# Grouped attention stage: waits at the first unit of each head group, and the base count of the `added` semaphore

A Trainium2 kernel in raw Bass, reviewed for correctness before it was run.

## The reference

~~~python
import numpy as np
import jax
import jax.numpy as jnp
def _softmax(x, axis=-1):
    return jax.nn.softmax(x, axis=axis)
def _gelu(x):
    return jax.nn.gelu(x, approximate=True)
def _silu(x):
    return jax.nn.silu(x)
def _sigmoid(x):
    return jax.nn.sigmoid(x)
def _layernorm(x, axis=-1, eps=1e-05):
    m = jnp.mean(x, axis=axis, keepdims=True)
    v = jnp.var(x, axis=axis, keepdims=True)
    return (x - m) / jnp.sqrt(v + eps)
def _scatter_add(tgt, idx, src, axis=0):
    return tgt.at[idx].add(src)
def _segment_sum(src, seg, n):
    return jax.ops.segment_sum(src, seg, n)
kernel_name = 'mk_decoder_preln_d1_seqx_r4_7b4e37'
def setup_inputs(seed: int=0):
    np.random.seed(seed)
    _w = jnp.asarray
    def _rec_inputs():
        import jax
        import jax.numpy as jnp
        _rk = jax.random.key(seed)
        x = -0.000125 + 0.9999 * jax.random.normal(jax.random.fold_in(_rk, 1), (2, 512, 1024), jnp.float32)
        _lenS = 512 - jax.random.randint(jax.random.fold_in(_rk, 7), (2,), 0, max(1, 512 // 4) + 1, jnp.int32)
        _lenS2 = 1024 - jax.random.randint(jax.random.fold_in(_rk, 8), (2,), 0, max(1, 1024 // 4) + 1, jnp.int32)
        _ctx_4096P = jax.random.normal(jax.random.fold_in(_rk, 11), (2, 16, 1024), jnp.float32)
        _ctx_4096c = jax.random.dirichlet(jax.random.fold_in(_rk, 511), 0.3 * jnp.ones((16,), jnp.float32), (2, 1024))
        _ctx_4096t = jnp.einsum('bsk,bkd->bsd', _ctx_4096c, _ctx_4096P)
        _ctx_4096t = _ctx_4096t * jax.lax.rsqrt(jnp.mean(jnp.square(_ctx_4096t)) + 1e-12) * 0.953939
        ctx_4096 = -5.72187e-05 + 0.999849 * (_ctx_4096t + 0.3 * jax.random.normal(jax.random.fold_in(_rk, 611), (2, 1024, 1024), jnp.float32))
        return (x, ctx_4096)
    x, ctx_4096 = _rec_inputs()
    def _L0_attn_setup():
        import jax, jax.numpy as jnp
        import numpy as np
        NUM_HEADS = 32
        NUM_KV_HEADS = 8
        HEAD_DIM = 128
        ROPE_THETA = 10000.0
        def _rope_cos_sin(seq_len, head_dim, dtype):
            inv_freq = 1.0 / ROPE_THETA ** (jnp.arange(0, head_dim, 2, dtype=jnp.float32) / head_dim)
            t = jnp.arange(seq_len, dtype=jnp.float32)
            freqs = jnp.outer(t, inv_freq)
            emb = jnp.concatenate([freqs, freqs], axis=-1)
            return (jnp.cos(emb).astype(dtype), jnp.sin(emb).astype(dtype))
        def _rotate_half(x):
            h = x.shape[-1] // 2
            return jnp.concatenate([-x[..., h:], x[..., :h]], axis=-1)
        def _apply_rope(x, cos, sin):
            return x * cos[None, None] + _rotate_half(x) * sin[None, None]
        key = jax.random.key(seed)
        ks = jax.random.split(key, 5)
        B, S, H = (1, 512, 1024)
        return {'hidden_states': jax.random.normal(ks[0], (B, S, H), dtype=jnp.float32), 'Wq': jax.random.normal(ks[1], (H, NUM_HEADS * HEAD_DIM), dtype=jnp.float32) * 0.02, 'Wk': jax.random.normal(ks[2], (H, NUM_KV_HEADS * HEAD_DIM), dtype=jnp.float32) * 0.02, 'Wv': jax.random.normal(ks[3], (H, NUM_KV_HEADS * HEAD_DIM), dtype=jnp.float32) * 0.02, 'Wo': jax.random.normal(ks[4], (NUM_HEADS * HEAD_DIM, H), dtype=jnp.float32) * 0.02}
    _L0_attn_all = _L0_attn_setup()
    _L0_attn_in = {k: v for k, v in _L0_attn_all.items() if k in ('Wq', 'Wk', 'Wv', 'Wo')}
    del _L0_attn_all
    def _L0_xattn_setup():
        import jax, jax.numpy as jnp
        import numpy as np
        QMIN = 0.0
        QMAX = 255.0
        def fake_quant(x, scale, zp):
            s = scale.reshape(())
            z = zp.reshape(())
            q = jnp.clip(jnp.round(x / s + z), QMIN, QMAX)
            return (q - z) * s
        key = jax.random.key(seed)
        k1, k2 = jax.random.split(key)
        B, M, K, N = (4, 512, 1024, 1024)
        x1 = jax.random.normal(k1, (B, M, K), dtype=jnp.float32)
        x2 = jax.random.normal(k2, (B, K, N), dtype=jnp.float32)
        x1_scale = jnp.full((1,), 8.0 / 255.0, dtype=jnp.float32)
        x1_zp = jnp.full((1,), 128.0, dtype=jnp.float32)
        x2_scale = jnp.full((1,), 8.0 / 255.0, dtype=jnp.float32)
        x2_zp = jnp.full((1,), 128.0, dtype=jnp.float32)
        return {'x1': x1, 'x2': x2, 'x1_scale': x1_scale, 'x1_zp': x1_zp, 'x2_scale': x2_scale, 'x2_zp': x2_zp}
    _L0_xattn_all = _L0_xattn_setup()
    _L0_xattn_in = {k: v for k, v in _L0_xattn_all.items() if k in ('x1_scale', 'x1_zp', 'x2_scale', 'x2_zp')}
    del _L0_xattn_all
    def _L0_ffn_setup():
        import jax, jax.numpy as jnp
        import numpy as np
        IN_F = 1024
        OUT_F = 1024
        RANK = 8
        NUM_EXPERTS = 64
        TOP_K = 16
        ROUTER_DIM = 16
        ALPHA = 32
        SCALING = ALPHA / TOP_K
        BOTTLENECK = NUM_EXPERTS * RANK
        key = jax.random.key(seed)
        ks = jax.random.split(key, 5)
        x = jax.random.normal(ks[0], (4, 1024, IN_F), dtype=jnp.float32)
        bound_a = float(np.sqrt(6.0 / IN_F))
        A_w = jax.random.uniform(ks[1], (BOTTLENECK, IN_F), jnp.float32, -bound_a, bound_a)
        B_w = jax.random.normal(ks[2], (OUT_F, BOTTLENECK), dtype=jnp.float32) * 0.02
        Wq_w = jax.random.normal(ks[3], (ROUTER_DIM, IN_F), dtype=jnp.float32) * 0.02
        keys = jax.random.normal(ks[4], (NUM_EXPERTS, ROUTER_DIM), dtype=jnp.float32) * 0.01
        return {'x': x, 'A_w': A_w, 'B_w': B_w, 'Wq_w': Wq_w, 'keys': keys}
    _L0_ffn_all = _L0_ffn_setup()
    _L0_ffn_in = {k: v for k, v in _L0_ffn_all.items() if k in ('A_w', 'B_w', 'Wq_w', 'keys')}
    del _L0_ffn_all
    return {'x': x, 'ctx_4096': ctx_4096, 'L0_attn_Wq': _L0_attn_in['Wq'], 'L0_attn_Wk': _L0_attn_in['Wk'], 'L0_attn_Wv': _L0_attn_in['Wv'], 'L0_attn_Wo': _L0_attn_in['Wo'], 'L0_xattn_x1_scale': _L0_xattn_in['x1_scale'], 'L0_xattn_x1_zp': _L0_xattn_in['x1_zp'], 'L0_xattn_x2_scale': _L0_xattn_in['x2_scale'], 'L0_xattn_x2_zp': _L0_xattn_in['x2_zp'], 'L0_ffn_A_w': _L0_ffn_in['A_w'], 'L0_ffn_B_w': _L0_ffn_in['B_w'], 'L0_ffn_Wq_w': _L0_ffn_in['Wq_w'], 'L0_ffn_keys': _L0_ffn_in['keys']}
def reference(x, ctx_4096, L0_attn_Wq, L0_attn_Wk, L0_attn_Wv, L0_attn_Wo, L0_xattn_x1_scale, L0_xattn_x1_zp, L0_xattn_x2_scale, L0_xattn_x2_zp, L0_ffn_A_w, L0_ffn_B_w, L0_ffn_Wq_w, L0_ffn_keys):
    import jax
    import jax.numpy as jnp
    def _L0_attn_ref(hidden_states, Wq, Wk, Wv, Wo):
        import jax, jax.numpy as jnp
        import numpy as np
        NUM_HEADS = 32
        NUM_KV_HEADS = 8
        HEAD_DIM = 128
        ROPE_THETA = 10000.0
        def _rope_cos_sin(seq_len, head_dim, dtype):
            inv_freq = 1.0 / ROPE_THETA ** (jnp.arange(0, head_dim, 2, dtype=jnp.float32) / head_dim)
            t = jnp.arange(seq_len, dtype=jnp.float32)
            freqs = jnp.outer(t, inv_freq)
            emb = jnp.concatenate([freqs, freqs], axis=-1)
            return (jnp.cos(emb).astype(dtype), jnp.sin(emb).astype(dtype))
        def _rotate_half(x):
            h = x.shape[-1] // 2
            return jnp.concatenate([-x[..., h:], x[..., :h]], axis=-1)
        def _apply_rope(x, cos, sin):
            return x * cos[None, None] + _rotate_half(x) * sin[None, None]
        B, S, H = hidden_states.shape
        nh, nkv, hd = (NUM_HEADS, NUM_KV_HEADS, HEAD_DIM)
        groups = nh // nkv
        q = (hidden_states @ Wq).reshape(B, S, nh, hd).transpose(0, 2, 1, 3)
        k = (hidden_states @ Wk).reshape(B, S, nkv, hd).transpose(0, 2, 1, 3)
        v = (hidden_states @ Wv).reshape(B, S, nkv, hd).transpose(0, 2, 1, 3)
        cos, sin = _rope_cos_sin(S, hd, q.dtype)
        q = _apply_rope(q, cos, sin)
        k = _apply_rope(k, cos, sin)
        k = jnp.repeat(k, groups, axis=1)
        v = jnp.repeat(v, groups, axis=1)
        scale = 1.0 / jnp.sqrt(jnp.asarray(hd, dtype=q.dtype))
        logits = jnp.einsum('bhqd,bhkd->bhqk', q, k) * scale
        causal = jnp.tril(jnp.ones((S, S), dtype=bool))
        neg = jnp.asarray(jnp.finfo(logits.dtype).min, dtype=logits.dtype)
        logits = jnp.where(causal[None, None], logits, neg)
        attn = jax.nn.softmax(logits.astype(jnp.float32), axis=-1).astype(q.dtype)
        out = jnp.einsum('bhqk,bhkd->bhqd', attn, v)
        out = out.transpose(0, 2, 1, 3).reshape(B, S, nh * hd)
        return out @ Wo
    def _L0_xattn_ref(x1, x2, x1_scale, x1_zp, x2_scale, x2_zp):
        import jax, jax.numpy as jnp
        import numpy as np
        QMIN = 0.0
        QMAX = 255.0
        def fake_quant(x, scale, zp):
            s = scale.reshape(())
            z = zp.reshape(())
            q = jnp.clip(jnp.round(x / s + z), QMIN, QMAX)
            return (q - z) * s
        q1 = fake_quant(x1, x1_scale, x1_zp)
        q2 = fake_quant(x2, x2_scale, x2_zp)
        return jnp.matmul(q1, q2)
    def _L0_ffn_ref(x, A_w, B_w, Wq_w, keys):
        import jax, jax.numpy as jnp
        import numpy as np
        IN_F = 1024
        OUT_F = 1024
        RANK = 8
        NUM_EXPERTS = 64
        TOP_K = 16
        ROUTER_DIM = 16
        ALPHA = 32
        SCALING = ALPHA / TOP_K
        BOTTLENECK = NUM_EXPERTS * RANK
        q = jnp.einsum('bsd,rd->bsr', x, Wq_w)
        scores = jnp.einsum('bsr,er->bse', q, keys)
        top_vals, top_idx = jax.lax.top_k(scores, TOP_K)
        top_w = jax.nn.softmax(top_vals, axis=-1)
        gate = jnp.sum(jax.nn.one_hot(top_idx, NUM_EXPERTS, dtype=top_w.dtype) * top_w[..., None], axis=-2)
        z = jnp.einsum('bsd,nd->bsn', x, A_w)
        z = z.reshape(*z.shape[:-1], NUM_EXPERTS, RANK)
        z_gated = (z * gate[..., None]).reshape(*z.shape[:-2], BOTTLENECK)
        out = jnp.einsum('bsn,on->bso', z_gated, B_w) * SCALING
        return out
    x = x + _L0_attn_ref(_layernorm(x, axis=-1), L0_attn_Wq, L0_attn_Wk, L0_attn_Wv, L0_attn_Wo)
    x = x + _L0_xattn_ref(_layernorm(x, axis=-1), ctx_4096, L0_xattn_x1_scale, L0_xattn_x1_zp, L0_xattn_x2_scale, L0_xattn_x2_zp)
    x = x + _L0_ffn_ref(_layernorm(x, axis=-1), L0_ffn_A_w, L0_ffn_B_w, L0_ffn_Wq_w, L0_ffn_keys)
    return x
_drawn_inputs = setup_inputs
def setup_inputs(seed=0):
    import zlib
    import numpy as np
    out = dict(_drawn_inputs(seed))
    spreads = {}
    factors = {'L0_ffn_A_w': 8.0, 'L0_ffn_B_w': 8.0, 'L0_ffn_Wq_w': 8.0, 'L0_ffn_keys': 8.0}
    for name, (base, spread) in spreads.items():
        noise = np.random.default_rng([zlib.crc32(name.encode()), seed]).standard_normal(out[name].shape)
        drawn = base * np.exp(spread * noise) if base else spread * noise
        out[name] = jnp.asarray(drawn.astype(out[name].dtype))
    for name, factor in factors.items():
        out[name] = (out[name] * factor).astype(out[name].dtype)
    return out
~~~

## The kernel before

This version passed the check below.

Parts that the change does not touch are left out, as marked.

~~~python
from contextlib import ExitStack
import numpy as np
import concourse.bass as bass
from concourse import mybir
BACC = {"dynamic_dma_scratch_size": 2048}
P = 128
ALU = mybir.AluOpType
ACT = mybir.ActivationFunctionType
AX = mybir.AxisListType
F32 = mybir.dt.float32
F32R = mybir.dt.float32r
BF16 = mybir.dt.bfloat16
HEAD = 128
GROUPS = 8
HPG = 4
ROPE_THETA = 10000.0
EPS = 1e-5
EXPERTS, RANK, TOP_K, ROUTER = 64, 8, 16, 16
SCALING = 32 / TOP_K
MAGIC = 1.5 * 2.0 ** 23
MIDDLE = 128.0
NEVER = -3.0e38
MASKED = -1.0e30
BODY = ["Q1", "Q2", "Q3", "Q0'", "K'", "V'", "A0", "A1", "B0", "B1"]
LAST = ["Q1", "Q2", "Q3", "A0", "A1", "B0", "B1"]
FIRST = ["Q0'", "K'", "V'"]
PLACE = dict(zip(BODY, [2, 0, 1, 2, 0, 1, 2, 0, 1, 0]))
PIECES = 28
ROPED = 10
SCORE_AT = {3: (0, 0), 2: (1, 0), 1: (2, 0), 0: (1, 384)}
PROB_AT = {3: 0, 2: 512, 1: 896, 0: 1152}
TILE_ORDER = (3, 2, 0, 1)
TILES_NEEDED = (1, 3, 3, 4)
KEYS_AT = {0: 0, 1: 512, 3: 896, 2: 1024}
CHUNKS = ((0, (0,)), (512, (1, 3)), (1024, (2,)))
CHUNK_WIDTH = (512, 512, 256)
def build(nc, x, ctx_in, Wq, Wk, Wv, Wo, x1s, x1z, x2s, x2z, A_w, B_w, Wr, keys, cos_in, sin_in, out,
          stages=3):
    NB, S, D = x.shape
    KT = D // P
    TT = NB * S // P
    TPB = TT // NB
    H = S
    x_t = x.rearrange("b (t p) d -> (b t) p d", p=P)
    out_t = out.rearrange("b (t p) d -> (b t) p d", p=P)
    def hold(es):
        def sb(name, shape, dt):
            return es.enter_context(nc.sbuf_tensor(name, shape, dt))
        def ps(name, shape, dt):
            return es.enter_context(nc.psum_tensor(name, shape, dt))
        def sem(name):
            return es.enter_context(nc.semaphore(name))
# ... lines 53 to 110 left out
def attention(nc, held, es, x_t, Wq, Wk, Wv, Wo, cos_in, sin_in,
              resid, ident, identb, stats, moments, rstd, lnw, KT, TT, TPB, H):
    sb, psum, sem = held
    SCALE = float(HEAD) ** -0.5
    D = KT * P
# ... lines 116 to 144 left out
    piece_done = sem("piece_done")
    added = sem("added")
    rope_parts, rope_sum, rope_hi, rope_done = (sem("rope_parts"), sem("rope_sum"), sem("rope_hi"),
                                                sem("rope_done"))
    v_staged, v_turned, v_hi, v_done = sem("v_staged"), sem("v_turned"), sem("v_hi"), sem("v_done")
    score_done = sem("score_done")
    peak_done, shift_done = sem("peak_done"), sem("shift_done")
    exp_done = sem("exp_done")
    inv_done, prob_done = sem("inv_done"), sem("prob_done")
    turn_done, pT_hi, pT_lo = sem("turn_done"), sem("pT_hi"), sem("pT_lo")
    mix_done, o_hi, o_lo = sem("mix_done"), sem("o_hi"), sem("o_lo")
    def as32(ap):
        return ap.bitcast(F32)
    def o_place(h):
        return HPG if h == 0 else h
    def number(g, name, last):
        return len(FIRST) + len(BODY) * g + (LAST if last else BODY).index(name)
    def first_wo(last):
        return 6 if last else 12
    def freed(g, name, last):
        base = 6 + PIECES * g
        w = base + first_wo(last)
        return {"Q1": base, "Q2": base, "Q3": base, "Q0'": base + 2, "K'": base + 4, "V'": base + 6,
                "A0": base + (2 if last else 8), "A1": base + (4 if last else 10),
                "B0": base + (6 if last else 12), "B1": w + TT}[name]
    def source(g, name):
        if name[0] in "QKV":
            w, col = {"Q": (Wq, HPG), "K": (Wk, 1), "V": (Wv, 1)}[name[0]]
            head = g + 1 if name.endswith("'") else g
            head = head * col + (int(name[1]) if name[0] == "Q" else 0)
            return (w[:, bass.ds(head * HEAD, HEAD)].rearrange("(k p) c -> p k c", p=P), KT)
        half, pair = "AB".index(name[0]), int(name[1])
# ... lines 177 to 201 left out
    def _(pool):
# ... lines 203 to 206 left out
                                pattern=[[-1, P]], channel_multiplier=1).then_inc(ident_made, 1)
        nc.gpsimd.affine_select(out=maskb[:], in_=maskb[:], compare_op=ALU.is_ge, fill=MASKED, base=0,
                                pattern=[[-1, P]], channel_multiplier=1).then_inc(ident_made, 1)
        pool.wait_ge(ident_made, 2)
        nc.gpsimd.tensor_copy(identb[:], ident[:]).then_inc(ident_made, 1)
        def split(n, name, slot):
            pool.wait_ge(block_hi, n + 1)
            nc.gpsimd.tensor_tensor(ring[1][:, PLACE[name], :], raw[:, slot, :],
                                    as32(ring[0][:, PLACE[name], :]), ALU.subtract).then_inc(block_lo, 1)
        def rope_add(n):
            pool.wait_ge(rope_parts, n + 1)
            nc.gpsimd.tensor_tensor(rope[:, 0, :], rope[:, 0, :], rope[:, 1, :], ALU.add).then_inc(rope_sum, 1)
        def body(g, last):
            def sp(name):
                if last:
                    n = number(g, name, True)
                    split(n, name, n % 2)
                else:
                    i = BODY.index(name)
                    split(g * len(BODY) + (3 + i), name, (3 + i) % 2)
            rb = g * ROPED + 4
            sp("Q2")
            rope_add(rb)
            sp("Q3")
            rope_add(rb + 1)
            sp("A0" if last else "Q0'")
            rope_add(rb + 2)
            rope_add(rb + 3)
            sp("A1" if last else "K'")
            rope_add(rb + 4)
            rope_add(rb + 5)
            sp("B0" if last else "V'")
            if last:
                sp("B1")
                return
            rope_add(rb + 6)
            rope_add(rb + 7)
            sp("A0")
            rope_add(rb + 8)
            sp("A1")
            rope_add(rb + 9)
            sp("B0")
            sp("B1")
            split(g * len(BODY) + 13, "Q1", 1)
        split(0, "Q0'", 0)
        split(1, "K'", 1)
        split(2, "V'", 0)
        rope_add(0)
        rope_add(1)
        split(3, "Q1", 1)
        rope_add(2)
        rope_add(3)
        with pool.Fori(0, GROUPS - 1) as g:
            body(g, False)
        body(GROUPS - 1, True)
    @block.scalar
    def _(act):
        def root(h):
            act.wait_ge(var_ready, h + 1)
            nc.scalar.activation(lnw[:, 1, h * TPB:(h + 1) * TPB], lnw[:, 0, h * TPB:(h + 1) * TPB],
                                 ACT.Sqrt).then_inc(root_ready, 1)
        root(0)
        for n in range(2 * TT):
            if n == TT - 2:
                root(1)
            t, k0 = n // 2, 4 * (n % 2)
            act.wait_ge(ln_turned, n + 1)
            nc.scalar.copy(xn[0][:, k0:k0 + 4, t * P:(t + 1) * P],
                           ln_bank(score, turned, n)).then_inc(ln_hi, 1)
        def split(n, name, slot, uses, free):
            act.wait_ge(raw_in[slot], uses)
            if free is not None:
                act.wait_ge(piece_done, free)
            nc.scalar.copy(ring[0][:, PLACE[name], :], raw[:, slot, :]).then_inc(block_hi, 1)
        def rope_high(n, dst):
            act.wait_ge(rope_sum, n + 1)
            nc.scalar.copy(dst, rope[:, 0, :]).then_inc(rope_hi, 1)
        def v_high(n, b):
            act.wait_ge(v_turned, n + 1)
            nc.scalar.copy(vv[0][:, b, :, :], turned[:, b, :].rearrange("p (j c) -> p j c", c=HEAD)).then_inc(v_hi, 1)
        def body(g, last):
            def sp(name):
                if last:
                    n = number(g, name, True)
                    split(n, name, n % 2, 16 * (n // 2 + 1), freed(g, name, True))
                else:
                    i = BODY.index(name)
                    slot = (3 + i) % 2
                    split(None, name, slot, g * (16 * len(BODY) // 2) + 16 * ((3 + i) // 2 + 1),
                          freed(g, name, False))
            rb = g * ROPED + 4
            ub = g * 8
            def probs_high(u):
                for c in range(3):
                    act.wait_ge(turn_done, ub * 3 + (3 * u + c + 1))
                    if c == 0:
                        act.wait_ge(mix_done, ub + u)
                    nc.scalar.copy(pT[0][:, CHUNKS[c][0]:CHUNKS[c][0] + CHUNK_WIDTH[c]],
                                   turned_chunk(turned, mixed, c)).then_inc(pT_hi, 1)
            def exps(u):
                act.wait_ge(shift_done, ub + (u + 1))
                act.wait_ge(turn_done, ub * 3 + 3 * u)
                for i in TILE_ORDER:
                    w = P * (i + 1)
                    s, c = SCORE_AT[i]
                    nc.scalar.activation(prob[:, PROB_AT[i]:PROB_AT[i] + w], score[:, s, c:c + w], ACT.Exp,
                                         bias=shift[:, i:i + 1], scale=SCALE,
                                         accum_out=total[:, i:i + 1]).then_inc(exp_done, 1)
            def out_high(u):
                act.wait_ge(mix_done, ub + (u + 1))
                nc.scalar.copy(qo[0][:, o_place(u // 2), u % 2, :], mixed[:]).then_inc(o_hi, 1)
            for u in range(8):
                if u > 0:
                    probs_high(u - 1)
                    if u < 7 or not last:
                        h = u - 1
                        rope_high(rb + h, qo[0][:, (h // 2 + 1) % HPG, h % 2, :])
                exps_first = {0: "Q2", 1: "Q3"}
                if u in exps_first:
                    sp(exps_first[u])
                elif not last and u in (2, 4, 6):
                    sp({2: "Q0'", 4: "K'", 6: "V'"}[u])
                elif last and u in (2, 4, 6):
                    sp({2: "A0", 4: "A1", 6: "B0"}[u])
                exps(u)
                if u > 0:
                    out_high(u - 1)
            probs_high(7)
            if last:
                out_high(7)
                sp("B1")
                return
            rope_high(rb + 7, qo[0][:, 0, 1, :])
            sp("A0")
            rope_high(rb + 8, kT[0][:, 0, :])
            out_high(7)
            sp("A1")
            rope_high(rb + 9, kT[0][:, 1, :])
            sp("B0")
            v_high(g * 2 + 2, 0)
            v_high(g * 2 + 3, 1)
            sp("B1")
            split(None, "Q1", 1, g * (16 * len(BODY) // 2) + 16 * 7, 6 + PIECES * g + 12 + TT)
        split(0, "Q0'", 0, 16, None)
        split(1, "K'", 1, 16, None)
        split(2, "V'", 0, 32, None)
        rope_high(0, qo[0][:, 0, 0, :])
        rope_high(1, qo[0][:, 0, 1, :])
        split(3, "Q1", 1, 32, 2)
        rope_high(2, kT[0][:, 0, :])
        rope_high(3, kT[0][:, 1, :])
        v_high(0, 0)
        v_high(1, 1)
        with act.Fori(0, GROUPS - 1) as g:
            body(g, False)
        body(GROUPS - 1, True)
    @block.vector
    def _(dve):
        link = Links(dve, dve_link)
        def stage(t):
            return prob[:, 0:D] if t % 2 == 0 else rope[:, :, :].rearrange("p a c -> p (a c)")
        def ln_low(n):
            t, k0 = n // 2, 4 * (n % 2)
            dve.wait_ge(ln_hi, n + 1)
            nc.vector.tensor_tensor(xn[1][:, k0:k0 + 4, t * P:(t + 1) * P], ln_bank(score, turned, n),
                                    as32(xn[0][:, k0:k0 + 4, t * P:(t + 1) * P]), ALU.subtract).then_inc(ln_lo, 1)
        for h in range(2):
            ts = slice(h * TPB, (h + 1) * TPB)
            for t in range(h * TPB, (h + 1) * TPB):
                dve.wait_ge(x_in[t], 16)
                row_stats(nc, resid, stats, moments, t, link)
            row_scale_in(nc, moments, lnw, ts, var_ready)
            dve.wait_ge(root_ready, h + 1)
            row_scale_out(nc, lnw, rstd, ts, link)
            for t in range(h * TPB, (h + 1) * TPB):
                if t >= 2:
                    dve.wait_ge(ln_turned, 2 * t - 2)
                nc.vector.tensor_scalar(stage(t), resid[:, t, :], moments[:, t, 0:1], rstd[:, t:t + 1],
                                        ALU.subtract, ALU.mult).then_inc(ln_out, 1)
                if t >= 1:
                    ln_low(2 * t - 2)
                    ln_low(2 * t - 1)
        ln_low(2 * TT - 2)
        ln_low(2 * TT - 1)
        dve.wait_ge(tables_in, 32)
        def rope_products(m, n):
            b = bank[m[1]]
            if not isinstance(n, int) or n > 0:
                dve.wait_ge(rope_done, n)
            dve.wait_ge(piece_done, m[0] + 1)
            nc.vector.tensor_tensor(rope[:, 0, :], b[:], cos[:], ALU.mult)
            nc.vector.tensor_tensor(rope[0:64, 1, :], b[64:128, :], sin[64:128, :], ALU.mult)
            (nc.vector.tensor_tensor(rope[64:128, 1, :], b[0:64, :], sin[0:64, :], ALU.mult)
             .then_inc(rope_parts, 1))
        def rope_low(n, hi, lo):
            dve.wait_ge(rope_hi, n + 1)
            nc.vector.tensor_tensor(lo, rope[:, 0, :], as32(hi), ALU.subtract).then_inc(rope_done, 1)
        def v_stage(m, n, b):
            dve.wait_ge(rope_done, n)
            dve.wait_ge(piece_done, m[0] + 1)
            nc.vector.tensor_copy(rope[:, b, :], bank[m[1]][:]).then_inc(v_staged, 1)
        def v_low(n, b):
            dve.wait_ge(v_hi, n + 1)
            nc.vector.tensor_tensor(vv[1][:, b, :, :], turned[:, b, :].rearrange("p (j c) -> p j c", c=HEAD),
                                    as32(vv[0][:, b, :, :]), ALU.subtract).then_inc(v_done, 1)
        def body(g, last):
            rb, ub = g * ROPED + 4, g * 8
            mb = 6 + PIECES * g if isinstance(g, int) else g * PIECES + 6
            def m(j):
                return mb + j, j % 2
            def probs_low(u):
                for c in range(3):
                    sl = slice(CHUNKS[c][0], CHUNKS[c][0] + CHUNK_WIDTH[c])
                    dve.wait_ge(pT_hi, ub * 3 + (3 * u + c + 1))
                    nc.vector.tensor_tensor(pT[1][:, sl], turned_chunk(turned, mixed, c), as32(pT[0][:, sl]),
                                            ALU.subtract).then_inc(pT_lo, 1)
            def peaks(u):
                for n, i in enumerate(TILE_ORDER):
                    w = P * (i + 1)
                    s, c = SCORE_AT[i]
                    dve.wait_ge(score_done, ub * 4 + (4 * u + TILES_NEEDED[n]))
                    ins = nc.vector.reduce_max(peak[:, i:i + 1], score[:, s, c:c + w], AX.X)
                ins.then_inc(peak_done, 1)
                dve.wait_ge(peak_done, ub + (u + 1))
                nc.vector.tensor_scalar(shift[:], peak[:], -SCALE, None, ALU.mult).then_inc(shift_done, 1)
            def normalise(u):
                dve.wait_ge(exp_done, ub * 4 + (4 * u + 4))
                nc.vector.reciprocal(inv[:], total[:]).then_inc(inv_done, 1)
                dve.wait_ge(inv_done, ub + (u + 1))
                for i in TILE_ORDER:
                    sl = slice(PROB_AT[i], PROB_AT[i] + P * (i + 1))
                    ins = nc.vector.tensor_scalar(prob[:, sl], prob[:, sl], inv[:, i:i + 1], None, ALU.mult)
                ins.then_inc(prob_done, 1)
            def out_low(u):
                dve.wait_ge(o_hi, ub + (u + 1))
                nc.vector.tensor_tensor(qo[1][:, o_place(u // 2), u % 2, :], mixed[:],
                                        as32(qo[0][:, o_place(u // 2), u % 2, :]), ALU.subtract).then_inc(o_lo, 1)
            def add_piece(j, t, half):
                dve.wait_ge(piece_done, mb + (j + 1))
                sl = slice(half * 512, half * 512 + 512)
                nc.vector.tensor_tensor(resid[:, t, sl], bank[j % 2][:], resid[:, t, sl], ALU.add).then_inc(added, 1)
            def q_slot(h):
                return (h // 2 + 1) % HPG, h % 2
            for u in range(8):
                if u > 0:
                    probs_low(u - 1)
                peaks(u)
                if u > 0 and (u < 7 or not last):
                    s, b = q_slot(u - 1)
                    rope_low(rb + (u - 1), qo[0][:, s, b, :], qo[1][:, s, b, :])
                normalise(u)
                if u > 0:
                    out_low(u - 1)
                if u < 6 or not last:
                    rope_products(m(u), rb + u)
            probs_low(7)
            if last:
                out_low(7)
            else:
                rope_low(rb + 7, qo[0][:, 0, 1, :], qo[1][:, 0, 1, :])
                rope_products(m(8), rb + 8)
                out_low(7)
                rope_low(rb + 8, kT[0][:, 0, :], kT[1][:, 0, :])
                rope_products(m(9), rb + 9)
                rope_low(rb + 9, kT[0][:, 1, :], kT[1][:, 1, :])
                v_stage(m(10), rb + 10, 0)
                v_stage(m(11), rb + 10, 1)
                v_low(g * 2 + 2, 0)
            w = first_wo(last)
            for half in range(2):
                for t in range(TT):
                    add_piece(w + half * TT + t, t, half)
                    if half == 0 and t == 0 and not last:
                        v_low(g * 2 + 3, 1)
        rope_products((0, 0), 0)
        rope_low(0, qo[0][:, 0, 0, :], qo[1][:, 0, 0, :])
        rope_products((1, 1), 1)
        rope_low(1, qo[0][:, 0, 1, :], qo[1][:, 0, 1, :])
        rope_products((2, 0), 2)
        rope_low(2, kT[0][:, 0, :], kT[1][:, 0, :])
        rope_products((3, 1), 3)
        rope_low(3, kT[0][:, 1, :], kT[1][:, 1, :])
        v_stage((4, 0), 4, 0)
        v_stage((5, 1), 4, 1)
        v_low(0, 0)
        v_low(1, 1)
        with dve.Fori(0, GROUPS - 1) as g:
            body(g, False)
        body(GROUPS - 1, True)
    @block.tensor
    def _(pe):
        PASSES = ((0, 0), (0, 1), (1, 0))
        pe.wait_ge(ident_made, 3)
        for n in range(2 * TT):
            t, k0 = n // 2, 4 * (n % 2)
            if n % 2 == 0:
                pe.wait_ge(ln_out, t + 1)
            if n >= 4:
                pe.wait_ge(ln_lo, n - 3)
            src = prob[:, 0:D] if t % 2 == 0 else rope[:, :, :].rearrange("p a c -> p (a c)")
            dst = ln_bank(score, turned, n)
            for k in range(4):
                ins = nc.tensor.transpose(dst[:, k, :], src[:, (k0 + k) * P:(k0 + k + 1) * P], ident[:])
            ins.then_inc(ln_turned, 1)
        def project(par, name, b, n, steps=range(24)):
            place = PLACE[name]
            for s in steps:
                k, (a, c) = s // 3, PASSES[s % 3]
                if s == 0:
                    if b == 0:
                        pe.wait_ge(block_lo, n + 1)
                ins = nc.tensor.matmul(bank[par][:], ring[a][:, place, k * P:(k + 1) * P],
                                       xn[c][:, k, b * H:(b + 1) * H], start=(s == 0), stop=(s == 23))
                if s == 23:
                    ins.then_inc(piece_done, 1)
        def turn_values(n, b):
            pe.wait_ge(v_staged, n + 1)
            for j in range(TPB):
                ins = nc.tensor.transpose(turned[:, b, j * P:(j + 1) * P], rope[:, b, j * P:(j + 1) * P], ident[:])
            ins.then_inc(v_turned, 1)
        def body(g, last):
            rb, ub = g * ROPED + 4, g * 8
            def scores(u):
                h, b = u // 2, u % 2
                pe.wait_ge(rope_done, rb - 1 + u)
                if u > 0:
                    pe.wait_ge(exp_done, ub * 4 + 4 * u)
                else:
                    pe.wait_ge(exp_done, ub * 4)
                for i in TILE_ORDER:
                    w = P * (i + 1)
                    s, c = SCORE_AT[i]
                    dst = score[:, s, c:c + w]
                    for p, (a, e) in enumerate(PASSES):
                        nc.tensor.matmul(dst, qo[a][:, h, b, i * P:(i + 1) * P], kT[e][:, b, 0:w],
                                         start=(p == 0), stop=False)
                    nc.tensor.matmul(score[:, s, c + w - P:c + w], identb[:], maskb[:],
                                     start=False, stop=True).then_inc(score_done, 1)
            def turn_probs(u):
                pe.wait_ge(prob_done, ub + (u + 1))
                pe.wait_ge(pT_lo, ub * 3 + 3 * u)
                pe.wait_ge(o_lo, ub + u)
                for c in range(3):
                    dst = turned_chunk(turned, mixed, c)
                    for j in CHUNKS[c][1]:
                        for i in range(j, TPB):
                            col = KEYS_AT[j] - CHUNKS[c][0] + (i - j) * P
                            ins = nc.tensor.transpose(dst[:, col:col + P],
                                                      prob[:, PROB_AT[i] + j * P:PROB_AT[i] + (j + 1) * P], ident[:])
                    ins.then_inc(turn_done, 1)
            def mix(u):
                b = u % 2
                pe.wait_ge(v_done, g * 2 + (1 + b))
                pe.wait_ge(pT_lo, ub * 3 + (3 * u + 3))
                for j in range(TPB):
                    w = H - j * P
                    for p, (a, c) in enumerate(PASSES):
                        ins = nc.tensor.matmul(mixed[:, j * P:H], vv[a][:, b, j, :],
                                               pT[c][:, KEYS_AT[j]:KEYS_AT[j] + w],
                                               start=(j == 0 and p == 0), stop=(j == TPB - 1 and p == 2))
                ins.then_inc(mix_done, 1)
            def filler(u, steps):
                name = ("Q1", "Q1", "Q2", "Q2", "Q3", "Q3", "Q0'", "Q0'", "K'", "K'", "V'", "V'")[u]
                n = number(g, name, True) if last else g * len(BODY) + (3 + BODY.index(name))
                if steps[0] == 0:
                    if u < 2:
                        pe.wait_ge(added, g * (2 * TT))
                    else:
                        pe.wait_ge(rope_parts, rb + (u - 1))
                project(u % 2, name, u % 2, n, steps)
            def out_part(j, t, half, pairs):
                if pairs[0] == 0:
                    before = j - 2 - first_wo(last)
                    if before >= 0:
                        pe.wait_ge(added, g * (2 * TT) + (before + 1))
                    elif last:
                        pe.wait_ge(rope_parts, rb + (j - 1))
                    else:
                        pe.wait_ge(v_staged, g * 2 + (before + 5))
                for pair in pairs:
                    name = "AB"[half] + str(pair)
                    if t == 0:
                        n = number(g, name, True) if last else g * len(BODY) + (3 + BODY.index(name))
                        pe.wait_ge(block_lo, n + 1)
                    for k in (2 * pair, 2 * pair + 1):
                        for p, (a, c) in enumerate(PASSES):
                            ins = nc.tensor.matmul(
                                bank[j % 2][:], qo[a][:, o_place(k), t // TPB, (t % TPB) * P:(t % TPB + 1) * P],
                                ring[c][:, PLACE[name], (k % 2) * 512:(k % 2) * 512 + 512],
                                start=(k == 0 and p == 0), stop=(k == HPG - 1 and p == 2))
                if pairs[-1] == 1:
                    ins.then_inc(piece_done, 1)
            for u in range(8):
                scores(u)
                some = u < 6 or not last
                if some:
                    filler(u, range(0, 6))
                if u > 0:
                    mix(u - 1)
                if some:
                    filler(u, range(6, 24))
                turn_probs(u)
            if not last:
                filler(8, range(24))
            mix(7)
            if not last:
                filler(9, range(24))
                filler(10, range(24))
                filler(11, range(24))
                turn_values(g * 2 + 2, 0)
            w = first_wo(last)
            pe.wait_ge(o_lo, ub + 8)
            for half in range(2):
                out_part(w + half * TT, 0, half, (0,))
                out_part(w + half * TT + 1, 1, half, (0,))
                out_part(w + half * TT, 0, half, (1,))
                out_part(w + half * TT + 1, 1, half, (1,))
                if half == 0 and not last:
                    turn_values(g * 2 + 3, 1)
                for t in range(2, TT):
                    out_part(w + half * TT + t, t, half, (0, 1))
        pe.wait_ge(ln_lo, TT)
        project(0, "Q0'", 0, 0)
        pe.wait_ge(ln_lo, 2 * TT)
        project(1, "Q0'", 1, 0)
        pe.wait_ge(rope_parts, 1)
        project(0, "K'", 0, 1)
        pe.wait_ge(rope_parts, 2)
        project(1, "K'", 1, 1)
        pe.wait_ge(rope_parts, 3)
        project(0, "V'", 0, 2)
        pe.wait_ge(rope_parts, 4)
        project(1, "V'", 1, 2)
        turn_values(0, 0)
        turn_values(1, 1)
        with pe.Fori(0, GROUPS - 1) as g:
            body(g, False)
        body(GROUPS - 1, True)
def ln_bank(score, turned, n):
    b = score[:, n % 4, :] if n % 4 < 3 else turned[:, 0, :]
    return b.rearrange("p (k c) -> p k c", c=P)
def turned_chunk(turned, mixed, c):
    return turned[:, c, :] if c < 2 else mixed[:, 0:256]
def context(nc, held, es, ctx_in, x1s, x1z, x2s, x2z, A_w, Wr, aT, rT,
            resid, ident, identb, stats, moments, rstd, lnw, KT, TT, TPB, H):
    sb, psum, sem = held
    D = KT * P
    NB = TT // TPB
    NT = NB * KT
    NC = 4
    scal = sb("scal", [P, 4], F32)
    calc = sb("calc", [P, 12], F32)
    one = sb("one", [P, P], BF16)
    craw = sb("craw", [P, NC, D], F32)
    q2 = sb("q2", [P, NB, KT, D], BF16)
    q1 = sb("q1", [P, 2, D], BF16)
    q1T = sb("q1T", [P, KT, TT * P], BF16)
    norm = sb("norm", [P, 2, D], F32)
    colterm = sb("colterm", [P, NB, D], F32)
    rowterm = sb("rowterm", [P, TT], F32)
    araw = sb("araw", [P, 4, D], F32)
    rraw = sb("rraw", [ROUTER, D], F32)
    ab = [psum(f"ab{n}", [P, 4, P], F32) for n in range(2)]
    qb = [psum(f"qb{n}", [P, KT, P], BF16) for n in range(2)]
    cb = [psum(f"cb{n}", [P, 512], F32) for n in range(2)]
    mb = [psum(f"mb{n}", [P, 512], F32) for n in range(2)]
    scal_in = sem("scal_in")
    ctx_sem = [sem(f"ctx_in{n}") for n in range(NC)]
    w_in = [sem(f"w_in{n}") for n in range(5)]
    ones_made, calc_done = sem("ones_made"), sem("calc_done")
# ... lines 677 to 705 left out
    @block.scalar
    def _(act):
        def scale_ctx(n):
            act.wait_ge(ctx_sem[n % NC], 16 * (n // NC + 1))
            nc.scalar.activation(craw[:, n % NC, :], craw[:, n % NC, :], ACT.Identity, bias=Z2, scale=R2).then_inc(c_scaled, 1)
        def w_high(n):
            act.wait_ge(w_turned, n + 1)
            if n < 8:
                nc.scalar.copy(aT[0][:, 4 * (n % 2):4 * (n % 2) + 4, (n // 2) * P:(n // 2 + 1) * P],
                               ab[n % 2][:]).then_inc(w_hi, 1)
            else:
                act.wait_ge(ones_made, 3)
                nc.scalar.copy(rT[0][:, :, 0:ROUTER], router_bank(ab[0], KT)).then_inc(w_hi, 1)
        for h in range(2):
            act.wait_ge(var_ready, h + 1)
            nc.scalar.activation(lnw[:, 1, h * TPB:(h + 1) * TPB], lnw[:, 0, h * TPB:(h + 1) * TPB],
                                 ACT.Sqrt).then_inc(root_ready, 1)
        act.wait_ge(calc_done, 1)
        for t in range(TT):
            w_high(t)
            scale_ctx(2 * t)
            act.wait_ge(normed, t + 1)
            nc.scalar.activation(norm[:, t % 2, :], norm[:, t % 2, :], ACT.Identity, bias=Z1, scale=R1).then_inc(n_scaled, 1)
            scale_ctx(2 * t + 1)
            act.wait_ge(q_turned, t + 1)
            nc.scalar.copy(q1T[:, :, t * P:(t + 1) * P], qb[t % 2][:]).then_inc(q_copied, 1)
        w_high(8)
    @block.vector
    def _(dve):
# ... lines 735 to 761 left out
        def w_low(n):
            dve.wait_ge(w_hi, n + 1)
            if n < 8:
                d = (slice(None), slice(4 * (n % 2), 4 * (n % 2) + 4), slice((n // 2) * P, (n // 2 + 1) * P))
                nc.vector.tensor_tensor(aT[1][d], ab[n % 2][:], aT[0][d].bitcast(F32), ALU.subtract).then_inc(w_lo, 1)
            else:
                nc.vector.tensor_tensor(rT[1][:, :, 0:ROUTER], router_bank(ab[0], KT),
                                        rT[0][:, :, 0:ROUTER].bitcast(F32), ALU.subtract).then_inc(w_lo, 1)
        for t in range(TT):
# ... lines 771 to 777 left out
            to_integer(q1[:, t % 2, :], norm[:, t % 2, :], n_quant,
                       ((q_turned, t - 1),) if t >= 2 else ())
            quant_ctx(2 * t + 1)
        w_low(8)
# ... lines 782 to 801 left out
    def _(pe):
        def turn_w(n):
# ... lines 804 to 806 left out
            if n < 8:
                for k in range(4):
                    kk = 4 * (n % 2) + k
                    ins = nc.tensor.transpose(ab[n % 2][:, k, :], araw[:, n // 2, kk * P:(kk + 1) * P], ident[:])
            else:
                for k in range(KT):
                    ins = nc.tensor.transpose(router_bank(ab[0], KT)[:, k, :], rraw[:, k * P:(k + 1) * P],
# ... lines 814 to 854 left out
def experts(nc, held, es, out_t, B_w, keys, aT, rT,
            resid, ident, identb, stats, moments, rstd, lnw, KT, TT, TPB, H):
    sb, psum, sem = held
    D = KT * P
    N = EXPERTS * RANK
    NT = N // P
    PASSES = ((0, 0), (0, 1), (1, 0))
# ... lines 862 to 892 left out
    LN_FILLS, B_FILLS = 2 * TT, KT
# ... lines 894 to 913 left out
    @block.scalar
    def _(act):
        for h in range(2):
            act.wait_ge(var_ready, h + 1)
            nc.scalar.activation(lnw[:, 1, h * TPB:(h + 1) * TPB], lnw[:, 0, h * TPB:(h + 1) * TPB],
                                 ACT.Sqrt).then_inc(root_ready, 1)
        def high(n):
            act.wait_ge(turned, n + 1)
            if n > LN_FILLS + B_FILLS:
                act.wait_ge(o_done, 2 * (n - LN_FILLS - B_FILLS))
            nc.scalar.copy(target(n)[0], lb[n % 2][:]).then_inc(hi, 1)
        for n in range(LN_FILLS + B_FILLS):
            high(n)
        act.wait_ge(k_turned, 1)
        nc.scalar.copy(keysT[:], kb[0:ROUTER, 0:EXPERTS]).then_inc(k_done, 1)
        for b in range(2):
            act.wait_ge(q_done, b + 1)
            nc.scalar.copy(qT[:, b * 512:(b + 1) * 512], ob[b][0:ROUTER, :]).then_inc(q_read, 1)
        act.wait_ge(shifted, 1)
        nc.scalar.activation(weight[:], weight[:], ACT.Exp).then_inc(exped, 1)
        for t in range(TT):
# ... lines 935 to 1002 left out
    def _(pe):
# ... lines 1004 to 1024 left out
        for b in range(2):
            for k in range(KT):
                for p, (a, c) in enumerate(PASSES):
                    ins = nc.tensor.matmul(ob[b][:], rT[a][:, k, :], xn[c][:, k, b * 512:(b + 1) * 512],
                                           start=(k == 0 and p == 0), stop=(k == KT - 1 and p == 2))
            ins.then_inc(q_done, 1)
        pe.wait_ge(k_done, 1)
# ... lines 1032 to 1035 left out
        def hidden(t):
            if t >= 2:
                pe.wait_ge(z_gated, t - 1)
            for k in range(KT):
                for p, (a, c) in enumerate(PASSES):
                    ins = nc.tensor.matmul(zb[t % 2][:], xn[a][:, k, t * P:(t + 1) * P], aT[c][:, k, :],
                                           start=(k == 0 and p == 0), stop=(k == KT - 1 and p == 2))
            ins.then_inc(z_done, 1)
        hidden(0)
        hidden(1)
        for t in range(TT):
# ... lines 1047 to 1055 left out
            for half in range(2):
# ... lines 1057 to 1059 left out
                for j in range(NT):
                    for p, (a, c) in enumerate(PASSES):
                        ins = nc.tensor.matmul(ob[m % 2][:], zT[a][:, j, :], bT[c][:, j, half * 512:half * 512 + 512],
                                               start=(j == 0 and p == 0), stop=(j == NT - 1 and p == 2))
                ins.then_inc(o_done, 1)
def rope_tables():
# ... lines 1066 to 1071 left out
_INS = ["x", "ctx_4096", "L0_attn_Wq", "L0_attn_Wk", "L0_attn_Wv", "L0_attn_Wo", "L0_xattn_x1_scale",
        "L0_xattn_x1_zp", "L0_xattn_x2_scale", "L0_xattn_x2_zp", "L0_ffn_A_w", "L0_ffn_B_w",
        "L0_ffn_Wq_w", "L0_ffn_keys"]
def kernel(**inputs):
# ... lines 1076 to 1080 left out
    args = [nc.dram_tensor(n, a.shape, mybir.dt.from_np(a.dtype), kind="ExternalInput").ap() for n, a in arrays.items()]
    x = arrays["in_x"]
    out = nc.dram_tensor("out", x.shape, F32, kind="ExternalOutput").ap()
# ... lines 1084 to 1087 left out
~~~

## The change

The attention stage runs eight head groups, seven in a hardware loop and one unrolled, and its engines meet through counting semaphores whose targets are functions of `g` and `u`. Several waits at `u == 0` ask for a count that is zero in the first group and that the same engine has already established, directly or through another engine, in later groups. The change drops those waits and keeps them for `u > 0`. For the output accumulator, DVE raises `added` once before the prologue and every target on it moves up by one, so that the bank-reuse wait is never against zero.

~~~diff
--- before.py
+++ after.py
@@ -298,15 +298,16 @@
             ub = g * 8
             def probs_high(u):
                 for c in range(3):
                     act.wait_ge(turn_done, ub * 3 + (3 * u + c + 1))
-                    if c == 0:
+                    if c == 0 and u > 0:
                         act.wait_ge(mix_done, ub + u)
                     nc.scalar.copy(pT[0][:, CHUNKS[c][0]:CHUNKS[c][0] + CHUNK_WIDTH[c]],
                                    turned_chunk(turned, mixed, c)).then_inc(pT_hi, 1)
             def exps(u):
                 act.wait_ge(shift_done, ub + (u + 1))
-                act.wait_ge(turn_done, ub * 3 + 3 * u)
+                if u > 0:
+                    act.wait_ge(turn_done, ub * 3 + 3 * u)
                 for i in TILE_ORDER:
                     w = P * (i + 1)
                     s, c = SCORE_AT[i]
                     nc.scalar.activation(prob[:, PROB_AT[i]:PROB_AT[i] + w], score[:, s, c:c + w], ACT.Exp,
@@ -477,8 +478,9 @@
                 for t in range(TT):
                     add_piece(w + half * TT + t, t, half)
                     if half == 0 and t == 0 and not last:
                         v_low(g * 2 + 3, 1)
+        dve.sem_inc(added, 1)
         rope_products((0, 0), 0)
         rope_low(0, qo[0][:, 0, 0, :], qo[1][:, 0, 0, :])
         rope_products((1, 1), 1)
         rope_low(1, qo[0][:, 0, 1, :], qo[1][:, 0, 1, :])
@@ -530,10 +532,8 @@
                 h, b = u // 2, u % 2
                 pe.wait_ge(rope_done, rb - 1 + u)
                 if u > 0:
                     pe.wait_ge(exp_done, ub * 4 + 4 * u)
-                else:
-                    pe.wait_ge(exp_done, ub * 4)
                 for i in TILE_ORDER:
                     w = P * (i + 1)
                     s, c = SCORE_AT[i]
                     dst = score[:, s, c:c + w]
@@ -543,10 +543,11 @@
                     nc.tensor.matmul(score[:, s, c + w - P:c + w], identb[:], maskb[:],
                                      start=False, stop=True).then_inc(score_done, 1)
             def turn_probs(u):
                 pe.wait_ge(prob_done, ub + (u + 1))
-                pe.wait_ge(pT_lo, ub * 3 + 3 * u)
-                pe.wait_ge(o_lo, ub + u)
+                if u > 0:
+                    pe.wait_ge(pT_lo, ub * 3 + 3 * u)
+                    pe.wait_ge(o_lo, ub + u)
                 for c in range(3):
                     dst = turned_chunk(turned, mixed, c)
                     for j in CHUNKS[c][1]:
                         for i in range(j, TPB):
@@ -569,17 +570,17 @@
                 name = ("Q1", "Q1", "Q2", "Q2", "Q3", "Q3", "Q0'", "Q0'", "K'", "K'", "V'", "V'")[u]
                 n = number(g, name, True) if last else g * len(BODY) + (3 + BODY.index(name))
                 if steps[0] == 0:
                     if u < 2:
-                        pe.wait_ge(added, g * (2 * TT))
+                        pe.wait_ge(added, g * (2 * TT) + 1)
                     else:
                         pe.wait_ge(rope_parts, rb + (u - 1))
                 project(u % 2, name, u % 2, n, steps)
             def out_part(j, t, half, pairs):
                 if pairs[0] == 0:
                     before = j - 2 - first_wo(last)
                     if before >= 0:
-                        pe.wait_ge(added, g * (2 * TT) + (before + 1))
+                        pe.wait_ge(added, g * (2 * TT) + (before + 2))
                     elif last:
                         pe.wait_ge(rope_parts, rb + (j - 1))
                     else:
                         pe.wait_ge(v_staged, g * 2 + (before + 5))
~~~

## The check

The check is the build for the chip, then a run in the instruction-level simulator with its race detector on. The run must end, and the outputs must be finite and agree with the reference within bounds. The ways it can end:

A. it passes
B. a data race: two accesses to the same memory (SBUF, PSUM or DRAM) that nothing orders, a PSUM bank conflict among them
C. a semaphore race: a wait that different increments can meet, or an increment or clear that is not ordered with a wait and can change what the wait sees
D. deadlock or hang: instructions wait on each other for ever, whether the build finds the cycle, the simulator stops, or the run times out
E. NaN or inf turns up in an output or on the way
F. wrong values: finite, but they differ from the reference by more than the check allows
G. a read of memory that was never written or still holds another tile's data, or an access out of bounds
H. the build refuses the kernel: no space, an operand or instruction that the hardware rules do not allow, or a check of the builder such as low-precision accumulation
I. the chip stops the program with an error

## The review, before the run

Sizes: x is (2, 512, 1024), so TT = 8, TPB = 4 and `2 * TT` = 16. For group g, `ub` = 8g, and the next group's `ub` equals this group's `ub + 8`. At g = 0 every removed wait had target 0 and ordered nothing. The question is whether g = 1..7 still has each ordering.

**`probs_high(0)` without `mix_done >= ub`.** ACT overwrites `pT[0]`, which PE read in the previous group's `mix(7)`. ACT ran `out_high(7)` in that body, with `act.wait_ge(mix_done, ub + (u + 1))`, which is ub_prev + 8. That is the dropped target, on the same engine. All looped bodies run `out_high(7)`, including g = 6 ahead of the unrolled last. Safe.

**`exps(0)` without `turn_done >= ub*3`.** ACT overwrites `prob`, read by PE in `turn_probs(7)`. `probs_high(7)` at c = 2 waited for `ub * 3 + (3 * u + c + 1)` = 3·ub_prev + 24 = 3·ub. Safe. `total` is still covered, because `shift_done` comes from DVE after its earlier reciprocal.

**`scores(0)` without `exp_done >= ub*4`.** This is the place that deserves the least trust, because no direct PE wait replaces it. PE overwrites the three `score` banks, read by ACT's `exps(7)` and DVE's `peaks(7)`.
- PE's previous `turn_probs(7)` waited `prob_done >= ub_prev + 8`.
- DVE raises that count in `normalise(7)`, after `dve.wait_ge(exp_done, ub * 4 + (4 * u + 4))` = 4·ub_prev + 32, meaning all four activations of that unit.
- The DVE peaks precede it in DVE order.

The chain ACT → DVE → PE is complete, so there is neither a stale read nor a PSUM bank conflict. In group 0 the LN use of `score` is closed by `pe.wait_ge(ln_lo, 2 * TT)`.

**`turn_probs(0)` without `pT_lo` and `o_lo`.** It writes `turned` and `mixed[:, 0:256]`.
- `mix(7)` waited `pT_lo >= 3·ub_prev + 24`.
- The PE body waits `pe.wait_ge(o_lo, ub + 8)` before its output pieces.
- `turned` is also used by `turn_values`. Its readers `v_high` and `v_low` are ordered by the kept `prob_done >= ub + 1`, since both `v_low` calls precede the next `normalise(0)` on DVE and each waits for `v_hi`.

All covered.

**`added`.** One early increment plus 16 per group gives 1 + 16g at the start of group g.
- Filler at u < 2 waits `g * (2 * TT) + 1`: every add of the earlier groups, exactly.
- After add k of the group the count is 16g + k + 2. `out_part` waits `before + 2` with before = k: the add that used the same bank two pieces ago.
- Last group: j = 8 gives before = 0 and target 114, met by its first add. Looped group: j = 14 gives before = 0 and target 16g + 2.
- Both uses were shifted. A single missed shift would have released a bank one add early.

**First wait on `added >= 1`.** The increment stands after LN and before `rope_products((0, 0), 0)`, so PE cannot block on it for ever. It carries no data ordering, but none is asked of it. `bank[0]` and `bank[1]` are free because `turn_values(0, 0)` and `turn_values(1, 1)` waited `v_staged >= 1` and `>= 2`.

**Semaphore race.** Every visible increment of `added` is issued by DVE. `sem_inc` precedes all the adds in program order, and the adds complete in order. The final count is 129. No wait can be met by a wrong increment.

**Residual doubts.** A wait on `added` in the omitted sync lines would now be met one add early. Those loads are paced by the weight ring, and `freed` uses `piece_done`. The builder must also accept `sem_inc` on the vector engine.

Shapes, dtypes, addresses and arithmetic are untouched, so finite and correct values follow if the ordering holds.

A 88%, B 4%, C 3%, D 2%, E 0.3%, F 0.7%, G 0.3%, H 1.5%, I 0.2%
Forecast: A

## The result

The version passed the check.

## Which parts matter

Each of these was run through the same check:

- the change without its part at lines 308 to 308 (from `act.wait_ge(turn_done, ub * 3 + 3 * u)`) of the kernel before: passed the check
- the change without its part at lines 547 to 548 (from `pe.wait_ge(pT_lo, ub * 3 + 3 * u)`) of the kernel before: passed the check
- the change without its part at lines 573 to 581 (from `pe.wait_ge(added, g * (2 * TT))`) of the kernel before: failed with a data race ("PsumBankConflict: PSUM bank conflict (core 0): DVE READ(bank0) and the earlier PE WRITE(bank0) both use PSUM bank 0, partitions 0-31, and nothing orders them: the earlier instruction is PE instruction #849 and engine DVE is only synchronized with PE instructions through #830. Two engines may not access one 2048-byte PSUM bank within the same 32-partition quadrant at the same time, reads included and whether or not their bytes overlap (here partitions 0-127 on PE and 0-127 on DVE): the bank is one single-ported RAM per partition and the hardware does not ")

## Why

Two things had to hold. Every wait dropped at `u == 0` needed another path in groups 1 to 7, and the targets on `added` in `out_part` had to move with its new base.

**The output banks.** This is where one of the runs below failed. `dve.sem_inc(added, 1)` makes the count 16g + 1 at the start of group g. After the add of index k in that group it is 16g + k + 2. The piece of index k + 2 goes into the same bank, because `bank[j % 2]` alternates. Its wait, `g * (2 * TT) + (before + 2)` with before = k, therefore needs exactly the add that read the bank.

The run without the part at lines 573 to 581 kept the early increment but left the old targets in `filler` and `out_part`. It failed with a PSUM bank conflict: a DVE read and an earlier PE write of bank 0 that nothing orders. The numbers agree. In a looped group, j = 14 would wait for 16g + 1, which holds before any add of that group. PE could then overwrite the bank before DVE had read j = 12. If the ids count PE's matmuls and transposes from its start, #830 is the last one of j = 12 in the first looped trip and #849 lies in j = 14; whether later trips reuse these ids is not shown.

That run put back both targets together. By counting, `out_part` alone explains the failure.
- With the old `filler` target 16g, the wait for u = 0 is met by the add of j = 26 of the group before, the last reader of `bank[0]`.
- For u = 1, PE has already passed `scores(1)`. Its `exp_done` wait needs `exps(0)`, which needs `shift_done`, which DVE raises after all the earlier adds.

So the old `filler` target should be harmless to the banks. Each target on its own was not run.

**The early increment.** The shifted targets without `dve.sem_inc(added, 1)` should deadlock in group 0 (not run). PE would stop in `filler(0)` at `added >= 1`, before the projection that raises `piece_done` to 7. DVE reaches `rope_products(m(0), rb)` before any `add_piece` and waits there for that projection.

**`scores(0)`.** PE overwrites banks that ACT read in `exps(7)`. PE's `turn_probs(7)` waited for `prob_done`. DVE raises it after `dve.wait_ge(exp_done, ub * 4 + (4 * u + 4))`, and DVE's own peaks come earlier still. If `normalise` raised `prob_done` without first waiting for all four activations, this chain would break, though by the code `exps(7)` would still precede `scores(0)`: PE's waits on `pT_lo` in `mix(7)` and on `o_lo` follow `pT_hi` and `o_hi`, which ACT raises after `exps(7)` (not run).

**`exps(0)` and `probs_high(0)`.** ACT itself waited in the body before: `probs_high(7)` for `turn_done` up to 3·ub, and `out_high(7)` for `mix_done` up to ub. DVE's last reads of `pT[0]` precede the `prob_done` that PE needs before it raises the next `turn_done`.

**`turn_probs(0)`.** PE passed `pT_lo` in `mix(7)` and `o_lo` at `pe.wait_ge(o_lo, ub + 8)`.

Two runs bear on these cuts. One kept the old `turn_done` wait in `exps`; the other kept the old `pT_lo` and `o_lo` waits. Both passed, as did the full change without them. Those waits are thus redundant for this check. The cuts in `probs_high` and `scores` were part of the full change and of every run above; no run put either of them back.

The evidence does not settle what the omitted lines do with these semaphores. It shows only that the whole kernel passes with them.

## On a chip

The check does not show the chip's timing. The PSUM page of the Trainium skill says an update issued by the sequencer alone may fire before earlier engine work completes. By the code that would be harmless, since the first wait on `added` guards no data and PE has separately waited for `ln_lo` and `v_staged`.

## The review in hindsight

The forecast was right. The deciding steps were the count of `added` (1 + 16g at the start, 16g + k + 2 after an add) and the chain ACT → DVE → PE that closes `scores(0)`. The run with the old targets failed with a bank conflict, as the review's remark about a bank released early would lead one to expect.

There is one real flaw: "A single missed shift would have released a bank one add early." That holds for `out_part` but was not worked out for `filler`. There the bank parity matters. The old target 16g is met by the add of j = 26, which is the last reader of `bank[0]`. For u = 1, `scores(1)` already orders PE after all earlier adds through `exp_done` and `shift_done`. By the code, missing that shift alone would not expose a bank, though it was not run separately.

The review also spent its least trust on `scores(0)`. Its chain stands, and the shifted targets are the only place where a run above shows a failure.

## What to carry to other kernels

When a semaphore gets an extra starting increment, recompute every target on it with the number of the access that must have finished. Here leaving the old targets gave a PSUM bank conflict. When a wait at the start of a loop trip is removed, look for the same count in the previous trip, on the same engine or through a chain of other engines. Check that the count covers every reader of the memory, and check the first trip separately. Here the versions with and without the waits in `exps` and `turn_probs` passed; that shows nothing about another kernel.
